# A change to a kernel

A Trainium2 kernel in raw Bass. Each change is traced through the code before it is run; then its result is given, and at the end why.

## The inputs

From the reference program:

~~~python
kernel_name = 'mk_xattn_ffn_d1_seqx_r4_f5fc03'
~~~

The reference program's inputs, by name, type and shape:

~~~text
x: float32 [8, 256, 512]
ctx_2048: float32 [8, 256, 512]
L0_xattn_Wi: float32 [1536, 16]
L0_xattn_bi: float32 [16]
L0_xattn_Wf: float32 [1536, 16]
L0_xattn_bf: float32 [16]
L0_xattn_ln_scale: float32 [512]
L0_ffn_gate_up_packed: int32 [2816, 64]
L0_ffn_gate_up_scales: float16 [4, 2816]
L0_ffn_down_packed: int32 [512, 176]
L0_ffn_down_scales: float16 [11, 512]
~~~

## The kernel

This version passes the check below. Parts that the changes do not touch are left out, as marked.

~~~python
from contextlib import ExitStack
import concourse.bass as bass
from concourse import mybir
F32 = mybir.dt.float32
F16 = mybir.dt.float16
I32 = mybir.dt.int32
ALU = mybir.AluOpType
ACT = mybir.ActivationFunctionType
AX = mybir.AxisListType
P = 128
B, S, E, NH = 8, 256, 512, 16
DH = E // NH
PAIRS = B // 2
TT = 2 * S // P
KT = E // P
HG = P // DH
I = 1408
FT = I // P
GU = 2 * FT
HALF = P // 2
GROW = GU * KT
MW = HALF // 2
QROW = GROW // 4
CHUNK = QROW * MW
OW = E // 4
BLKS = 2
UNITS = 2 * KT
PX = 1024.0
EPS_LN = 1e-5
EPS = 1e-6
FP4_SCALE = 16384.0
SIGN_MASK = 0x80008000 - (1 << 32)
MAGN_MASK = 0x0E000E00
VAR_MAX = 1e38
RSQRT_START = float(0x5F3759DF)
ROWS = DH + NH
GCOLS = 2 * DH
TDEEP = 4
SCORES_AT = tuple(2 * u + 1 for u in range(UNITS))
SCORES = {h: u for u, h in enumerate(SCORES_AT)}
EXPS = {h - 2: u for u, h in enumerate(SCORES_AT) if u}
MASKS = EXPS
VALUES = {h + 1: u for u, h in enumerate(SCORES_AT)}
READ_O = {h + 2: u for u, h in enumerate(SCORES_AT)}
ADD = {h + 2: u for u, h in enumerate(SCORES_AT)}
SQUARES = {SCORES_AT[-2] + 3: 0, SCORES_AT[-1] + 3: 1}
SPARE = 19
LATE = 2
UP_CHUNKS = 8
UP_FIRST = 3
UP_EARLY = 5
DOWN_CHUNKS = 4
WORDS_AT = {1 + 2 * i: UP_EARLY + i for i in range(UP_CHUNKS - UP_EARLY + DOWN_CHUNKS)}
CONVERT_AT = {2 * i + 2: i for i in range(UP_CHUNKS)}
class Chain:
    def __init__(self, eng, sem):
        self.eng, self.sem, self.per, self.n, self.base = eng, sem, None, 0, 0
    def start(self, p):
        if self.per is None and self.n:
            self.per = self.n
        self.base = 0 if self.per is None else p * self.per
        self.n = 0
    def inc(self, ins):
        ins.then_inc(self.sem, 1)
        self.n += 1
    def wait(self):
        self.eng.wait_ge(self.sem, self.base + self.n)
    def link(self, ins):
        self.inc(ins)
        self.wait()
def xattn_ffn(nc, x, ctx, ctxT, w_gates, b_gates, ln_scale, gu_bytes, gu_scales, dn_bytes, dn_scales, out):
# ... lines 72 to 75 left out
    negm_dram = nc.dram_tensor("negm_dram", (2 * NH, S), F32, kind="Internal").ap()
    es = ExitStack()
    with es:
        def sb(name, shape, dt=F32):
            return es.enter_context(nc.sbuf_tensor(name, shape, dt))
        def sem(name):
            return es.enter_context(nc.semaphore(name))
        ident = sb("ident", [P, P])
# ... lines 84 to 98 left out
        negm = sb("negm", [P, 4, HG, S])
        dmat = sb("dmat", [P, 2, 2, BLKS, HG // 2, P])
# ... lines 101 to 113 left out
        nm = sb("nm", [ROWS, S])
# ... lines 115 to 128 left out
        gu_words = ts[:].rearrange("p a b c -> p (a b c)").bitcast(I32)[:, 0:GROW * MW].rearrange(
            "p (o w) -> p o w", w=MW)
# ... lines 131 to 145 left out
        pf = es.enter_context(nc.psum_tensor("pf", [P, 4, 512], F32))
        pq = es.enter_context(nc.psum_tensor("pq", [P, 3, 512], F32))
        po = es.enter_context(nc.psum_tensor("po", [P, 512], F32))
        pm = pq[:, 2]
        def spare(q, h):
            if isinstance(q, int) and q == PAIRS - 1:
                return h % 2 == 1
            return h == 0 or h % 2 == 1 and h >= SPARE + (LATE if q == 0 else 0)
        def slot(q, h):
            return h - LATE if q == 0 else h
        def bank(q, h, g):
            if spare(q, h):
                return pq[:, g] if g < 3 else po[:]
            return pf[:, g]
        def bank_back(p):
            return pf[:, 3] if p == 1 else pm
        def bank_qk(p, u, half):
            return pf[:, 2 * half] if p == 0 and u % 2 else pq[:, 2 * half]
        def bank_y(p, n):
            return po[:] if n == 2 else pq[:, min(n, 2)]
        s_const = sem("s_const")
        s_ln = sem("s_ln")
        s_scales = sem("s_scales")
        s_up = sem("s_up")
        s_down = sem("s_down")
        s_dsc = sem("s_dsc")
        s_dnb = sem("s_dnb")
        s_x = sem("s_x")
        s_xg = sem("s_xg")
        s_ctx = sem("s_ctx")
# ... lines 176 to 178 left out
        s_negm = [sem(f"s_negm{i}") for i in range(4)]
# ... lines 180 to 198 left out
        v_ready = sem("v_ready")
        xT_done = sem("xT_done")
        xT_read = sem("xT_read")
        g_done = sem("g_done")
        absf_ready = sem("absf_ready")
        softp_ready = sem("softp_ready")
        nm_ready = sem("nm_ready")
        am_ready = sem("am_ready")
        back_done = sem("back_done")
        aT_ready = sem("aT_ready")
        floor_ready = sem("floor_ready")
        qk_half = sem("qk_half")
        qk_done = sem("qk_done")
        vw_ready = sem("vw_ready")
        st_done = sem("st_done")
# ... lines 214 to 245 left out
        def take_wait(eng):
            eng.sem_inc(waits_taken, 1)
        block = es.enter_context(nc.Block())
        @block.sync
        def _(sp):
            def load_ctx(p):
                if not (isinstance(p, int) and p == 0):
                    sp.wait_ge(st_done, UNITS * p)
                    take_wait(sp)
                    sp.wait_ge(v_ready, TT * p)
                sp.dma_start(ctx_sb[:], ctx_pairs[p]).then_inc(s_ctx, 16)
            def load_ctxT(p):
                if not (isinstance(p, int) and p == 0):
                    sp.wait_ge(qk_done, UNITS * p)
                for k in range(KT):
                    sp.dma_start(xT[:, KT + k].rearrange("q (b s) -> q b s", b=2), ctxT_pairs[p][:, k]
                                 ).then_inc(s_ctxT, 16)
            def load_xg(p, q):
                if p > 0:
                    sp.wait_ge(xT_done, KT * p)
                sp.dma_start(xg, x_pairs[p]).then_inc(s_xg, 16)
            def load_x(p):
                sp.dma_start(x_sb[:], x_pairs[p]).then_inc(s_x, 16)
# ... lines 269 to 276 left out
            def spread_negm(p):
                sp.wait_ge(nm_ready, p + 1)
                take_wait(sp)
                if not (isinstance(p, int) and p == 0):
                    sp.wait_ge(exp_done, 2 * UNITS * p)
                for b in range(2):
                    sp.dma_start(negm_dram[b * NH:(b + 1) * NH], nm[b * DH:b * DH + NH]).then_inc(s_nm, 16)
                sp.wait_ge(s_nm, 32 * p + 32)
                take_wait(sp)
                load_units(range(1))
                sp.wait_ge(back_done, p + 1)
                take_wait(sp)
                load_units(range(1, 4))
            def late_negm(p):
                for u in range(4, UNITS):
                    sp.wait_ge(exp_done, 2 * UNITS * p + 2 * u - 6)
                    load_units((u,))
            def load_units(units):
                for u in units:
                    hg, b = u // 2, u % 2
                    r = b * NH + hg * HG
                    sp.dma_start(negm[:, u % 4].rearrange("q h s -> q (h s)"),
                                 negm_dram[r:r + HG, :].rearrange("h s -> (h s)").partition_broadcast(P)
                                 ).then_inc(s_negm[u % 4], 16)
            def place_down():
                sp.wait_ge(gu_ready, UP_CHUNKS)
                sp.wait_ge(dn4_ready, DOWN_CHUNKS)
                sp.dma_start(dn_parts[:, :, 0], dn_fp4).then_inc(s_dnb, 16)
                sp.dma_start(dn_parts[:, :, 1], dn_scales.partition_broadcast(P)).then_inc(s_dsc, 16)
            def store(q, tiles):
                for tt in tiles:
                    sp.wait_ge(o_ready, TT * q + tt + 1)
                    sp.dma_start(out_pairs[q][:, tt], x_res[:, tt]).then_inc(s_out, 16)
                if tt == TT - 1:
                    sp.wait_ge(s_out, 16 * TT * q + 16 * TT)
                    take_wait(sp)
            def iteration(p, q, n):
                if q is not None:
                    keep_residual(q)
                if p is not None:
                    load_x(p)
                    late_negm(p)
                    if q is None:
                        load_xg(n, q)
                    if n is not None:
                        load_ctx(n)
                        load_ctxT(n)
                if n is not None and q is not None:
                    load_xg(n, q)
                if q is None:
                    place_down()
                if n is not None:
                    spread_negm(n)
                if q is not None:
                    store(q, range(TT))
            load_xg(0, None)
            sp.dma_start(w_gate[:], w_gates).then_inc(s_const, 16)
            sp.dma_start(bias_col[:], b_gates).then_inc(s_const, 16)
            load_ctxT(0)
            for half in range(2):
                sp.dma_start(gu_words[half * HALF:(half + 1) * HALF].rearrange("p o w -> p (o w)"), gu_bytes
                             ).then_inc(s_up, 16)
            sp.dma_start(sc_raw[:], gu_scales).then_inc(s_scales, 16)
            load_ctx(0)
            for half in range(2):
                sp.dma_start(dn_words[half * HALF:(half + 1) * HALF].rearrange("p o w -> p (o w)"), dn_bytes
                             ).then_inc(s_down, 16)
            sp.dma_start(ln_row[:], ln_scale.partition_broadcast(P)).then_inc(s_ln, 16)
            spread_negm(0)
            iteration(0, None, 1)
# ... lines 347 to 352 left out
        def _(pool):
            def setup():
                pool.memset(ident[:], 0.0).then_inc(const_ready, 1)
                pool.wait_ge(const_ready, 1)
                pool.affine_select(out=ident[:], in_=ident[:], compare_op=ALU.not_equal, fill=1.0, base=0,
                                   pattern=[[-1, P]], channel_multiplier=1).then_inc(const_ready, 1)
                pool.wait_ge(const_ready, 2)
                pool.memset(neghalf[:], -0.5).then_inc(const_ready, 1)
                pool.memset(v_sb[:, :, :, DH:DH + 1], 1.0).then_inc(const_ready, 1)
                pool.memset(own_rows[:], float(DH) ** -0.5).then_inc(const_ready, 1)
                pool.wait_ge(const_ready, 5)
                pool.affine_select(out=own_rows[:], in_=own_rows[:], compare_op=ALU.is_ge, fill=0.0, base=0,
                                   pattern=[[-DH, HG], [0, DH + 1]], channel_multiplier=1
                                   ).then_inc(const_ready, 1)
                pool.wait_ge(const_ready, 6)
                pool.affine_select(out=own_rows[:], in_=own_rows[:], compare_op=ALU.is_ge, fill=0.0,
                                   base=DH - 1, pattern=[[DH, HG], [0, DH + 1]], channel_multiplier=-1
                                   ).then_inc(const_ready, 1)
                pool.wait_ge(const_ready, 7)
            def rstd1(p):
                pool.wait_ge(var1_ready, p + 1)
                pool.tensor_tensor(rs[:, 0], vv[:, 0], neghalf[:, 0:TT], ALU.pow).then_inc(rstd1_ready, 1)
            def centre_v(p):
                pool.wait_ge(am_ready, 2 * p + 2)
                take_wait(pool)
                pool.wait_ge(vmean_ready, p + 1)
                pool.wait_ge(s_ctx, 16 * p + 16)
                if not (isinstance(p, int) and p == 0):
                    pool.wait_ge(pv_done, UNITS * p)
                for tt in range(TT):
                    m = vmean[:, 1, tt * NH:(tt + 1) * NH].unsqueeze(2).to_broadcast([P, NH, DH])
                    pool.tensor_tensor(v_sb[:, tt, :, 0:DH],
                                       ctx_sb[:, tt].rearrange("q (h d) -> q h d", d=DH), m, ALU.add
                                       ).then_inc(v_ready, 1)
            def mask(p, u):
                for half in range(2):
                    pool.wait_ge(exp_done, 2 * UNITS * p + 2 * u + 1 + half)
                    take_wait(pool)
                    d = dmat[:, u % 2, half].rearrange("q k h s -> q (k h) s")
                    pool.affine_select(out=d, in_=d, compare_op=ALU.is_ge, fill=0.0, base=0,
                                       pattern=[[0, HG], [1, P]], channel_multiplier=-1
                                       ).then_inc(mask_done, 1)
                hg, b = u // 2, u % 2
                if u == 0:
                    pool.wait_ge(v_ready, TT * p + TT)
                for half in range(2):
                    pool.wait_ge(mask_done, 2 * UNITS * p + 2 * u + 1 + half)
                    pool.tensor_tensor(vw[:, u % 2, 2 * half:2 * half + 2],
                                       v_sb[:, 2 * b, hg * HG + 2 * half:hg * HG + 2 * half + 2, :],
                                       dmat[:, u % 2, half, 0, :, P - 1:P].to_broadcast([P, 2, DH + 1]), ALU.mult
                                       ).then_inc(vw_ready, 1)
# ... lines 404 to 417 left out
            def norm2(p):
                pool.wait_ge(var2_ready, p + 1)
                pool.tensor_tensor(rs[:, 1], vv[:, 1], neghalf[:, 0:TT], ALU.pow).then_inc(rstd2_ready, 1)
            def sum_t(q, h):
                pool.wait_ge(t_ready, 4 * FT * q + 2 * h + 2)
                pool.wait_ge(acc_ready, 4 * FT * q + 2 * h + 2)
                acc = ffn[:, 4 + 2 * (h % 2) + h // 2 % 2]
                pool.tensor_tensor(acc, acc, ts[:, h % TDEEP, 1], ALU.add).then_inc(tsum_ready, 1)
            def gated(q, j):
                pool.wait_ge(tsum_ready, 2 * FT * q + 2 * j + 2)
                pool.wait_ge(gg_ready, FT * q + j + 1)
                pool.tensor_tensor(hT[:, j], ffn[:, 6 + j % 2], th[:, j % 2], ALU.mult
                                   ).then_inc(h_ready, 1)
            def down_scale(q, tt):
                pool.wait_ge(ss_ready, TT * q + tt + 1)
                c = slice(tt, tt + 1)
                pool.tensor_scalar(ms[:, c], ssq[:, c], 1.0 / E, EPS, ALU.mult, ALU.add).then_inc(ms_ready, 1)
                pool.wait_ge(ms_ready, TT * q + tt + 1)
                pool.tensor_tensor(yr[:, c], ms[:, c], neghalf[:, c], ALU.pow).then_inc(yr_ready, 1)
            def residual2(q, tt):
                pool.wait_ge(y_scaled, TT * q + tt + 1)
                pool.wait_ge(s_res, 16 * q + 16)
                pool.tensor_tensor(x_res[:, tt], x_res[:, tt], th[:, 1], ALU.add).then_inc(o_ready, 1)
            def iteration(p, q, n):
                for h in range(GU):
                    if h == 1 and q:
                        residual2(q - 1, TT - 1)
                    if q is not None:
                        sum_t(q, h)
                        if h % 2 == 1 and h > 1:
                            gated(q, h // 2 - 1)
                    if q == 0 and h == LATE:
                        mask(p, 0)
                    if p is not None and slot(q, h) in MASKS:
                        mask(p, MASKS[slot(q, h)])
                    if q is None and h == 14:
                        rstd1(n)
                if q is None:
                    by_ln_scale(p)
                    residual1(p)
                    norm2(p)
                    centre_v(n)
                    return
                gated(q, FT - 1)
                if n is not None:
                    rstd1(n)
                if p is not None:
                    by_ln_scale(p)
                down_scale(q, 0)
                if p is not None:
                    residual2(q, 0)
                down_scale(q, 1)
                if p is not None:
                    residual1(p)
                    residual2(q, 1)
                    norm2(p)
                down_scale(q, 2)
                if p is not None:
                    residual2(q, 2)
                if n is not None:
                    centre_v(n)
                    mask(n, 0)
                down_scale(q, 3)
            setup()
            rstd1(0)
            centre_v(0)
            mask(0, 0)
            iteration(0, None, 1)
            for p in range(1, PAIRS - 1):
                iteration(p, p - 1, p + 1)
            iteration(PAIRS - 1, PAIRS - 2, None)
            iteration(None, PAIRS - 1, None)
        @block.scalar
        def _(act):
            chain = Chain(act, act_g)
            def read_xT(p):
                for m in range(KT):
                    act.wait_ge(xT_done, KT * p + m + 1)
                    if m == 0 and not (isinstance(p, int) and p == 0):
                        act.wait_ge(qk_done, UNITS * p)
                        act.wait_ge(pv_done, UNITS * p)
                    act.activation(xT[:, m], pq[:, m % 2], ACT.Copy).then_inc(xT_read, 1)
            def norm1(p):
                act.wait_ge(nb_ready, p)
                for tt in range(TT):
                    last = act.activation(xg[:, tt], xg[:, tt], ACT.Identity, bias=nb[:, tt:tt + 1],
                                          scale=rs[:, 0, tt:tt + 1])
                last.then_inc(xn_ready, 1)
            def softplus(p):
                chain.start(p)
                act.wait_ge(absf_ready, p + 1)
                chain.link(act.activation(lf[:, 1], lf[:, 0], ACT.Exp, scale=-1.0))
                act.activation(lf[:, 2], lf[:, 1], ACT.Ln, bias=1.0).then_inc(softp_ready, 1)
            def floors(p):
                act.wait_ge(aT_ready, p + 1)
                if not (isinstance(p, int) and p == 0):
                    act.wait_ge(hvar_ready, p)
                act.activation(floor[:].rearrange("q b c h -> q c b h"),
                               bank_back(p)[:, 4 * DH:8 * DH].rearrange("q (c b h) -> q c b h", c=2, b=2)[:, :, :, 0:NH],
                               ACT.Exp).then_inc(floor_ready, 1)
                act.activation(decay[:], bank_back(p)[:, 8 * DH:10 * DH].rearrange("q (b h) -> q b h", b=2)[:, :, 0:NH], ACT.Exp
                               ).then_inc(floor_ready, 1)
            def exps(p, u, half):
                hg, b = u // 2, u % 2
                if half == 0:
                    act.wait_ge(s_negm[u % 4], 32 * p + 16 * (u // 4) + 16)
                    act.wait_ge(aT_ready, p + 1)
                    if u >= 2:
                        act.wait_ge(pv_done, UNITS * p + u - 1)
                    elif not (isinstance(p, int) and p == 0):
                        act.wait_ge(hvar_ready, p)
                for hh in range(HG // 2):
                    h = 2 * half + hh
                    bh = b * DH + hg * HG + h
                    for c in range(BLKS):
                        last = act.activation(dmat[:, u % 2, half, c, hh], negm[:, u % 4, h, c * P:(c + 1) * P],
                                              ACT.Exp, bias=aT[:, c, bh:bh + 1])
                last.then_inc(exp_done, 1)
            def read_o(p, u):
                hg, b = u // 2, u % 2
                act.wait_ge(pv_done, UNITS * p + u + 1)
                act.activation(tok[:, 2 * b:2 * b + 2, hg * HG:(hg + 1) * HG, :].rearrange(
                                   "q c h d -> q c (h d)"),
                               po[:, 0:2 * HG * (DH + 1)].rearrange("q (c n) -> q c n", c=2),
                               ACT.Copy).then_inc(o_read, 1)
# ... lines 543 to 577 left out
            def down_scaled(q, tt):
                act.wait_ge(yr_ready, TT * q + tt + 1)
                if tt > 0:
                    act.wait_ge(o_ready, TT * q + tt)
                act.activation(th[:, 1], pf[:, tt], ACT.Copy, scale=yr[:, tt:tt + 1]).then_inc(y_scaled, 1)
            def read_scales():
                act.wait_ge(s_scales, 16)
                raw = sc_raw[:].rearrange("q (g w o) -> q g w o", g=KT, w=2)
                scale = gu_scale[:].rearrange("q (g w o) -> q g w o", g=KT, w=2)
                for w, by in enumerate((1.0 / PX, 0.5 / PX)):
                    act.activation(scale[:, :, w], raw[:, :, w], ACT.Copy, scale=by).then_inc(sc_ready, 1)
            def convert(i):
                act.wait_ge(fp4_ready, i // 2 + 1)
                r = slice(i * QROW // 2, (i + 1) * QROW // 2)
                act.activation(gu_val[:].rearrange("q o g k -> q (o g) k")[:, r], gu_fp4[:, r], ACT.Copy,
                               scale=FP4_SCALE).then_inc(gu_ready, 1)
            def iteration(p, q, n):
                for h in range(GU):
                    if q is not None:
                        scale_t(q, h)
                        if q == 0 and h == 0:
                            floors(p)
                        if q == 0 and h == 1:
                            exps(p, 0, 0)
                            exps(p, 0, 1)
                    elif h in CONVERT_AT:
                        convert(CONVERT_AT[h])
                    if h == 0 and q:
                        down_scaled(q - 1, TT - 1)
                    if p is not None and slot(q, h) in READ_O:
                        read_o(p, READ_O[slot(q, h)])
                    if q is not None:
                        if h % 2 == 1 and h > 1:
                            tanh(q, h // 2 - 1)
                    if p is not None:
                        s = slot(q, h)
                        if s in EXPS:
                            exps(p, EXPS[s], 0)
                            if q is None:
                                exps(p, EXPS[s], 1)
                        if q is not None and s - 1 in EXPS:
                            exps(p, EXPS[s - 1], 1)
                        if s in SQUARES:
                            squares(p, SQUARES[s])
                if q is not None:
                    tanh(q, FT - 1)
                if n is not None:
                    norm1(n)
                if q is not None:
                    down_squares(q, 0)
                if p is not None and q is not None:
                    down_scaled(q, 0)
                if q is not None:
                    down_squares(q, 1)
                if n is not None:
                    read_xT(n)
                if p is not None and q is not None:
                    down_scaled(q, 1)
                if n is not None:
                    softplus(n)
                if q is not None:
                    down_squares(q, 2)
                if p is not None:
                    read_yT(p)
                if p is not None and q is not None:
                    down_scaled(q, 2)
                if n is not None and q is not None:
                    floors(n)
                    exps(n, 0, 0)
                    exps(n, 0, 1)
                if q is not None:
                    down_squares(q, 3)
            read_xT(0)
            read_scales()
            softplus(0)
            floors(0)
            exps(0, 0, 0)
            exps(0, 0, 1)
            iteration(0, None, 1)
            act.wait_ge(s_dnb, 16)
            for p in range(1, PAIRS - 1):
                iteration(p, p - 1, p + 1)
            iteration(PAIRS - 1, PAIRS - 2, None)
            iteration(None, PAIRS - 1, None)
        @block.tensor
        def _(pe):
            def turn_x(p):
                first = isinstance(p, int) and p <= 1
                pe.wait_ge(xn_ready, p + 1)
                if not (isinstance(p, int) and p == 0):
                    pe.wait_ge(prod_done, 2 * UNITS * p)
                    pe.wait_ge(later_ready, UNITS * p)
                if not first:
                    pe.wait_ge(t_ready, 4 * FT * (p - 1))
                for m in range(KT):
                    if m >= 2:
                        pe.wait_ge(xT_read, KT * p + m - 1)
                    for tt in range(TT):
                        last = pe.transpose(pq[:, m % 2, tt * P:(tt + 1) * P], xg[:, tt, m * P:(m + 1) * P],
                                            ident[:])
                    last.then_inc(xT_done, 1)
            def gate_sums(p):
                pe.wait_ge(xT_read, KT * (p + 1))
                pe.wait_ge(s_ctxT, 16 * KT * (p + 1))
                if isinstance(p, int) and p == 0:
                    pe.wait_ge(wg_ready, 1)
                elif not (isinstance(p, int) and p == 1):
                    pe.wait_ge(acc_ready, 4 * FT * (p - 1))
                for k in range(2 * KT):
                    for gate in range(2):
                        for b in range(2):
                            r = (2 * gate + b) * DH
                            last = pe.matmul(pm[r:r + DH, 0:S], w_gate[:, k, gate * DH:(gate + 1) * DH],
                                             xT[:, k, b * S:(b + 1) * S], start=(k == 0), stop=(k == 2 * KT - 1))
                last.then_inc(g_done, 1)
            def turn_back(p):
                pe.wait_ge(am_ready, 2 * p + 2)
                take_wait(pe)
                if p > 1:
                    pe.wait_ge(yl_ready, KT * p)
                for k in range(4):
                    pe.transpose(bank_back(p)[:, 2 * DH * k:2 * DH * k + ROWS], am[:, k // 2, k % 2 * P:(k % 2 + 1) * P],
                                 ident[0:ROWS, 0:ROWS])
                last = pe.transpose(bank_back(p)[:, 8 * DH:8 * DH + ROWS], lf[:, 0, P:S], ident[0:ROWS, 0:ROWS])
                last.then_inc(back_done, 1)
            def scores(p, q, u, hh):
                hg, b = u // 2, u % 2
                if u == 0 and hh == 0:
                    pe.wait_ge(floor_ready, 2 * p + 2)
                if hh == 0:
                    pe.wait_ge(xT_read, KT * p + hg + 1)
                    if p == 0:
                        if u > 1:
                            pe.wait_ge(prod_done, 2 * u - 2)
                    elif u > 0:
                        pe.wait_ge(prod_done, 2 * UNITS * p + 2 * u)
                    elif q is not None:
                        pe.wait_ge(t_ready, 4 * FT * q + 1)
                        pe.wait_ge(acc_ready, 4 * FT * q + 1)
                else:
                    pe.wait_ge(qk_half, UNITS * p + u + 1)
                for blk in range(BLKS):
                    t0 = b * S + blk * P
                    for half in range(2):
                        r = slice((2 * half + hh) * DH, (2 * half + hh + 1) * DH)
                        c = (blk * 2 + hh) * P
                        last = pe.matmul(bank_qk(p, u, half)[:, c:c + P], xT[r, KT + hg, t0:t0 + P],
                                         xT[r, hg, t0:t0 + P], start=True, stop=True)
                last.then_inc(qk_done if hh else qk_half, 1)
            def state_sums(p, q, u):
                hg, b = u // 2, u % 2
                pe.wait_ge(vw_ready, 2 * UNITS * p + 2 * u + 2)
                if u > 0:
                    pe.wait_ge(later_ready, UNITS * p + u)
                elif q is not None:
                    pe.wait_ge(t_ready, 4 * FT * q + 2)
                pe.matmul(pq[:, 1, 0:HG * (DH + 1)], ctx_sb[:, 2 * b, hg * P:(hg + 1) * P],
                          vw[:, u % 2].rearrange("q h d -> q (h d)"), start=True, stop=True
                          ).then_inc(st_done, 1)
            def values(p, q, u):
                hg, b = u // 2, u % 2
                if u == 0 and q is not None:
                    pe.wait_ge(acc_ready, 4 * FT * q + 2)
                if u == 0:
                    pe.wait_ge(v_ready, TT * p + TT)
                if u > 0:
                    pe.wait_ge(o_read, UNITS * p + u)
                elif not (isinstance(p, int) and p == 0):
                    pe.wait_ge(o_read, UNITS * p)
                for half in range(2):
                    pe.wait_ge(prod_done, 2 * UNITS * p + 2 * u + 1 + half)
                    for s in range(BLKS):
                        for hh in range(2):
                            h = 2 * half + hh
                            pe.matmul(po[:, (s * HG + h) * (DH + 1):(s * HG + h + 1) * (DH + 1)],
                                      dmat[:, u % 2, half, s, hh], v_sb[:, 2 * b + s, hg * HG + h],
                                      start=True, stop=True)
                pe.wait_ge(state_ready, UNITS * p + u + 1)
                pe.matmul(pq[:, 1, HG * (DH + 1):2 * HG * (DH + 1)], xT[:, hg, b * S + P:(b + 1) * S],
                          state[:, u % 2].rearrange("q h d -> q (h d)"), start=True, stop=True
                          ).then_inc(pv_done, 1)
# ... lines 759 to 774 left out
            def ffn_up(q, h):
# ... lines 776 to 789 left out
                for g in range(KT):
                    if q == 0 and h == 1 and g == 3:
                        pe.wait_ge(floor_ready, 4)
                    if spare(q, h) and (prev < 0 or not spare(q, prev)):
                        pass
# ... lines 795 to 801 left out
                    for part in range(2):
                        last = pe.matmul(bank(q, h, g), gu_val[:, h // 2 + h % 2 * FT, g], yT[:, part, g],
                                         start=(part == 0), stop=(part == 1))
                    last.then_inc(pu_done, 1)
            def down(q, tt, js):
                if tt == 0 and js[0] == 0:
# ... lines 808 to 813 left out
                    if tt == 0:
                        pe.wait_ge(h_ready, FT * q + j + 1)
                    last = pe.matmul(pf[:, tt], hT[:, j, tt * P:(tt + 1) * P], w_down[:, j],
                                     start=(j == 0), stop=(j == FT - 1))
                if js[-1] == FT - 1:
                    last.then_inc(dn_done, 1)
            def keep_busy(count):
                words = ident[:].bitcast(F16)
                for _ in range(count):
                    pe.matmul(pf[:, 3], words[:, 0:P], words.unsqueeze(1).to_broadcast([P, 2, 2 * P]),
                              start=True, stop=True)
            def iteration(p, q, n):
                for h in range(GU):
                    if q is not None:
                        ffn_up(q, h)
                    if p is not None:
                        s = slot(q, h)
                        if q is None and s in VALUES and VALUES[s] + 1 < UNITS:
                            scores(p, q, VALUES[s] + 1, 0)
                            keep_busy(6 if VALUES[s] == 0 else 3)
                        if s in VALUES:
                            values(p, q, VALUES[s])
                            if q is None and VALUES[s] + 1 < UNITS:
                                scores(p, q, VALUES[s] + 1, 1)
                                state_sums(p, q, VALUES[s] + 1)
                                keep_busy(6 if VALUES[s] == 0 else 3)
                        if s in SCORES and (q is not None or SCORES[s] == 0):
                            scores(p, q, SCORES[s], 0)
                            if q is None:
                                keep_busy(16)
                            state_sums(p, q, SCORES[s])
                            scores(p, q, SCORES[s], 1)
                if q is not None:
                    down(q, 0, range(FT))
                    down(q, 1, range(FT))
                if n is not None:
                    if q is None:
                        keep_busy(16)
                    turn_x(n)
                    gate_sums(n)
                    if q is None:
                        keep_busy(36)
                if q is not None:
                    down(q, 2, range(FT))
                if p is not None:
                    turn_y(p)
                if q is not None:
                    down(q, 3, range(FT - 3))
                if n is not None:
                    turn_back(n)
                if q is not None:
                    down(q, 3, range(FT - 3, FT))
            pe.wait_ge(const_ready, 2)
            turn_x(0)
            gate_sums(0)
            turn_back(0)
            iteration(0, None, 1)
            pe.wait_ge(gu_ready, 8)
            for p in range(1, PAIRS - 1):
                iteration(p, p - 1, p + 1)
            iteration(PAIRS - 1, PAIRS - 2, None)
            iteration(None, PAIRS - 1, None)
        @block.vector
        def _(dve):
            g1, g2, po_steps = Chain(dve, dve_g1), Chain(dve, dve_g2), Chain(dve, dve_p)
            def stats(chain, src, k, tt):
                chain.link(dve.bn_stats(bst[:, k, tt], src))
                take_wait(dve)
                chain.inc(dve.bn_aggr(mv[:, k, tt], bst[:, k, tt]))
            def norm1_sums(p, tiles=range(TT)):
                if tiles[0] == 0:
                    g1.start(p)
                    dve.wait_ge(s_xg, 16 * p + 16)
                for tt in tiles:
                    stats(g1, xg[:, tt], 0, tt)
                if tiles[-1] < TT - 1:
                    return
                g1.wait()
                dve.tensor_scalar(vv[:, 0], mv[:, 0, :, 1], EPS_LN, None, ALU.add).then_inc(var1_ready, 1)
            def shift1(p):
                dve.wait_ge(rstd1_ready, p + 1)
                dve.scalar_tensor_tensor(nb[:], mv[:, 0, :, 0], -1.0, rs[:, 0], ALU.mult, ALU.mult
                                         ).then_inc(nb_ready, 1)
            def norm1(p):
                dve.wait_ge(rstd1_ready, p + 1)
                for tt in range(TT):
                    last = dve.tensor_scalar(xg[:, tt], xg[:, tt], mv[:, 0, tt, 0:1], rs[:, 0, tt:tt + 1],
                                             ALU.subtract, ALU.mult)
                last.then_inc(xn_ready, 1)
            def v_means(p):
                dve.wait_ge(s_ctx, 16 * p + 16)
                g1.link(dve.tensor_reduce(vmean[:, 0], ctx_sb[:].rearrange("q t (h d) -> q (t h) d", d=DH),
                                       AX.X, ALU.add))
                dve.tensor_scalar(vmean[:, 1], vmean[:, 0], -1.0 / DH, None, ALU.mult).then_inc(vmean_ready, 1)
# ... lines 908 to 915 left out
            def input_rows(p):
                i = slice(2 * DH, 2 * DH + ROWS)
                g2.link(dve.tensor_scalar(gates[:, 0], pm[i, 0:S], bias_col[i], None, ALU.add))
            def scans(p):
                dve.wait_ge(softp_ready, p + 1)
                g2.link(dve.scalar_tensor_tensor(lf[:, 3], gates[:, 1], 0.0, lf[:, 2], ALU.min, ALU.subtract))
                g2.link(dve.tensor_tensor_scan(lf[:, 1], lf[:, 3], lf[:, 3], 0.0, ALU.add, ALU.min))
                ins = dve.tensor_tensor(am[:, 0], gates[:, 0], lf[:, 1], ALU.subtract)
                ins.then_inc(am_ready, 1)
                dve.wait_ge(am_ready, 2 * p + 1)
                g2.link(dve.tensor_tensor_scan(lf[:, 2], am[:, 0], am[:, 0], -3.0e38, ALU.max, ALU.max))
                if not (isinstance(p, int) and p == 0):
                    dve.wait_ge(s_nm, 32 * p)
                dve.tensor_scalar(nm[:], lf[:, 2], -1.0, None, ALU.mult).then_inc(nm_ready, 1)
                dve.wait_ge(nm_ready, p + 1)
                g2.link(dve.tensor_scalar(lf[:, 0, P:S], nm[:, P:S], nm[:, P - 1:P], None, ALU.subtract))
                dve.scalar_tensor_tensor(am[:, 1], lf[:, 2], -1.0, lf[:, 1], ALU.mult, ALU.subtract
                                         ).then_inc(am_ready, 1)
            def read_a(p):
                dve.wait_ge(back_done, p + 1)
                dve.tensor_copy(aT[:], bank_back(p)[:, 0:4 * DH].rearrange("q (c n) -> q c n", c=2)[:, :, 0:ROWS]
                                ).then_inc(aT_ready, 1)
# ... lines 938 to 946 left out
            def keep_state(p, u):
                dve.wait_ge(st_done, UNITS * p + u + 1)
                dve.tensor_tensor(state[:, u % 2], pq[:, 1, 0:HG * (DH + 1)].rearrange(
                    "q (h d) -> q h d", h=HG), own_rows[:], ALU.mult).then_inc(state_ready, 1)
            def later_part(p, u):
                hg, b = u // 2, u % 2
                dve.wait_ge(pv_done, UNITS * p + u + 1)
                if u == 0:
                    dve.wait_ge(floor_ready, 2 * p + 2)
                dve.tensor_tensor(later[:, u % 2], pq[:, 1, HG * (DH + 1):2 * HG * (DH + 1)].rearrange(
                                      "q (h d) -> q h d", h=HG),
                                  decay[:, b, hg * HG:(hg + 1) * HG].unsqueeze(2).to_broadcast(
                                      [P, HG, DH + 1]), ALU.mult).then_inc(later_ready, 1)
            def add_later(p, u):
                hg, b = u // 2, u % 2
                dve.wait_ge(o_read, UNITS * p + u + 1)
                dve.wait_ge(later_ready, UNITS * p + u + 1)
                o = tok[:, 2 * b + 1, hg * HG:(hg + 1) * HG, :]
                dve.tensor_tensor(o, o, later[:, u % 2], ALU.add).then_inc(o_whole, 1)
            def head_sums(p):
                po_steps.start(p)
                dve.wait_ge(osq_ready, 2 * p + 2)
                po_steps.inc(dve.tensor_reduce(hn[:, 0], osq, AX.X, ALU.add))
# ... lines 970 to 1034 left out
            def gate(q, j):
                dve.wait_ge(th_ready, FT * q + j + 1)
                dve.scalar_tensor_tensor(th[:, j % 2], th[:, j % 2], 1.0, ffn[:, 4 + j % 2],
                                         ALU.add, ALU.mult).then_inc(gg_ready, 1)
# ... lines 1039 to 1044 left out
            def step(ins):
                ins.then_inc(dve_w, 1)
                own[0] += 1
                dve.wait_ge(dve_w, own[0])
            def decode(words, dst, side):
                a, b = (bits[:, k * CHUNK:(k + 1) * CHUNK].rearrange("q (o w) -> q o w", w=MW) for k in range(2))
                step(dve.tensor_scalar(a, words, shifts[:, side:side + 1], None, ALU.logical_shift_left))
                step(dve.tensor_scalar(b, a, 3, MAGN_MASK, ALU.logical_shift_right, ALU.bitwise_and))
                step(dve.scalar_tensor_tensor(dst, a, SIGN_MASK, b, ALU.bitwise_and, ALU.bitwise_or))
            def gate_weights():
                dve.wait_ge(s_const, 16 * 2)
                dve.tensor_tensor(w_gate[:, KT:2 * KT], w_gate[:, KT:2 * KT], w_gate[:, 2 * KT:3 * KT],
                                  ALU.add).then_inc(wg_ready, 1)
            def decode_up(i):
                if i == 0:
                    dve.wait_ge(const_ready, 7)
                    dve.wait_ge(s_up, 32)
                r = slice(i // 2 * QROW, (i // 2 + 1) * QROW)
                decode(gu_words[:, r], gu_bits[:, r, i % 2], i % 2)
                if i % 2 == 1:
                    dve.sem_inc(fp4_ready, 1)
            def decode_down(i):
                if i == 0:
                    dve.wait_ge(s_down, 32)
# ... lines 1069 to 1077 left out
            def iteration(p, q, n):
                for h in range(GU):
# ... lines 1080 to 1091 left out
                        i = WORDS_AT[h]
                        decode_up(i) if i < UP_CHUNKS else decode_down(i - UP_CHUNKS)
                    if p is not None and s in VALUES:
                        later_part(p, VALUES[s])
                    if p is not None and s in ADD:
                        add_later(p, ADD[s])
                    if q is None and 11 <= h < 11 + TT:
                        norm1_sums(n, (h - 11,))
                    if q is None and h == 11 + TT:
                        shift1(n)
                if q is None:
                    head_sums(p)
                    head_scale(p)
                    norm2_sums(p)
                    gate_rows(n)
# ... lines 1107 to 1146 left out
                decode_up(i)
            gate_rows(0)
            input_rows(0)
            v_means(0)
            scans(0)
            read_a(0)
            for i in range(UP_FIRST, UP_EARLY):
                decode_up(i)
            iteration(0, None, 1)
            dve.wait_ge(sc_ready, 2)
            for p in range(1, PAIRS - 1):
                iteration(p, p - 1, p + 1)
            iteration(PAIRS - 1, PAIRS - 2, None)
            iteration(None, PAIRS - 1, None)
_INS = ["x", "ctx_2048", "ctx_T", "gate_weights", "gate_biases", "L0_xattn_ln_scale",
        "gate_up_bytes", "gate_up_scales", "down_bytes", "L0_ffn_down_scales"]
def kernel(**inputs):
# ... lines 1164 to 1183 left out
    for name in _INS:
        a = _np.ascontiguousarray(inputs[name])
        arrays[f"in_{name}"] = a
        args.append(nc.dram_tensor(f"in_{name}", a.shape, _mybir.dt.from_np(a.dtype), kind="ExternalInput").ap())
    args.append(nc.dram_tensor("out_0", (B, S, E), F32, kind="ExternalOutput").ap())
# ... lines 1189 to 1192 left out
~~~

## The check

Each version is built for the chip and then run in the instruction-level simulator with its race detector on. The run must end, and the outputs must be finite and agree with the reference within bounds. A version can fail by a data race, a semaphore race, a deadlock, NaN or inf, wrong values, a read of memory that it has not written, or a refusal by the build. The simulator fills memory that was never written with NaN and refuses most reads of bytes that still belong to an earlier tile.

## Change 1, to the kernel above

~~~diff
--- before.py
+++ after.py
@@ -47,8 +47,8 @@
 SPARE = 19
 LATE = 2
 UP_CHUNKS = 8
-UP_FIRST = 3
-UP_EARLY = 5
+UP_FIRST = 4
+UP_EARLY = 4
 DOWN_CHUNKS = 4
 WORDS_AT = {1 + 2 * i: UP_EARLY + i for i in range(UP_CHUNKS - UP_EARLY + DOWN_CHUNKS)}
 CONVERT_AT = {2 * i + 2: i for i in range(UP_CHUNKS)}
@@ -158,7 +158,7 @@
                 return pq[:, g] if g < 3 else po[:]
             return pf[:, g]
         def bank_back(p):
-            return pf[:, 3] if p == 1 else pm
+            return pf[:, 0] if p == 0 else pf[:, 3] if p == 1 else pm
         def bank_qk(p, u, half):
             return pf[:, 2 * half] if p == 0 and u % 2 else pq[:, 2 * half]
         def bank_y(p, n):
@@ -166,7 +166,7 @@
         s_const = sem("s_const")
         s_ln = sem("s_ln")
         s_scales = sem("s_scales")
-        s_up = sem("s_up")
+        s_up = [sem(f"s_up{i}") for i in range(2)]
         s_down = sem("s_down")
         s_dsc = sem("s_dsc")
         s_dnb = sem("s_dnb")
@@ -204,6 +204,7 @@
         softp_ready = sem("softp_ready")
         nm_ready = sem("nm_ready")
         am_ready = sem("am_ready")
+        bc_done = sem("bc_done")
         back_done = sem("back_done")
         aT_ready = sem("aT_ready")
         floor_ready = sem("floor_ready")
@@ -283,7 +284,8 @@
                     sp.dma_start(negm_dram[b * NH:(b + 1) * NH], nm[b * DH:b * DH + NH]).then_inc(s_nm, 16)
                 sp.wait_ge(s_nm, 32 * p + 32)
                 take_wait(sp)
-                load_units(range(1))
+                if not (isinstance(p, int) and p == 0):
+                    load_units(range(1))
                 sp.wait_ge(back_done, p + 1)
                 take_wait(sp)
                 load_units(range(1, 4))
@@ -316,8 +318,6 @@
                 if p is not None:
                     load_x(p)
                     late_negm(p)
-                    if q is None:
-                        load_xg(n, q)
                     if n is not None:
                         load_ctx(n)
                         load_ctxT(n)
@@ -329,15 +329,21 @@
                     spread_negm(n)
                 if q is not None:
                     store(q, range(TT))
+            def load_gu(part):
+                rows = slice(part * GROW // 2, (part + 1) * GROW // 2)
+                cols = slice(part * GROW * MW // 2, (part + 1) * GROW * MW // 2)
+                for half in range(2):
+                    sp.dma_start(gu_words[half * HALF:(half + 1) * HALF, rows].rearrange("p o w -> p (o w)"),
+                                 gu_bytes[:, cols]).then_inc(s_up[part], 16)
             load_xg(0, None)
             sp.dma_start(w_gate[:], w_gates).then_inc(s_const, 16)
             sp.dma_start(bias_col[:], b_gates).then_inc(s_const, 16)
+            load_gu(0)
             load_ctxT(0)
-            for half in range(2):
-                sp.dma_start(gu_words[half * HALF:(half + 1) * HALF].rearrange("p o w -> p (o w)"), gu_bytes
-                             ).then_inc(s_up, 16)
+            load_ctx(0)
+            load_gu(1)
+            load_xg(1, None)
             sp.dma_start(sc_raw[:], gu_scales).then_inc(s_scales, 16)
-            load_ctx(0)
             for half in range(2):
                 sp.dma_start(dn_words[half * HALF:(half + 1) * HALF].rearrange("p o w -> p (o w)"), dn_bytes
                              ).then_inc(s_down, 16)
@@ -372,14 +378,14 @@
             def rstd1(p):
                 pool.wait_ge(var1_ready, p + 1)
                 pool.tensor_tensor(rs[:, 0], vv[:, 0], neghalf[:, 0:TT], ALU.pow).then_inc(rstd1_ready, 1)
-            def centre_v(p):
+            def centre_v(p, tiles=range(TT)):
                 pool.wait_ge(am_ready, 2 * p + 2)
                 take_wait(pool)
                 pool.wait_ge(vmean_ready, p + 1)
                 pool.wait_ge(s_ctx, 16 * p + 16)
                 if not (isinstance(p, int) and p == 0):
                     pool.wait_ge(pv_done, UNITS * p)
-                for tt in range(TT):
+                for tt in tiles:
                     m = vmean[:, 1, tt * NH:(tt + 1) * NH].unsqueeze(2).to_broadcast([P, NH, DH])
                     pool.tensor_tensor(v_sb[:, tt, :, 0:DH],
                                        ctx_sb[:, tt].rearrange("q (h d) -> q h d", d=DH), m, ALU.add
@@ -393,7 +399,9 @@
                                        pattern=[[0, HG], [1, P]], channel_multiplier=-1
                                        ).then_inc(mask_done, 1)
                 hg, b = u // 2, u % 2
-                if u == 0:
+                if p == 0 and u < 2:
+                    pool.wait_ge(v_ready, 2 * u + 2)
+                elif u == 0:
                     pool.wait_ge(v_ready, TT * p + TT)
                 for half in range(2):
                     pool.wait_ge(mask_done, 2 * UNITS * p + 2 * u + 1 + half)
@@ -442,12 +450,12 @@
                 for h in range(GU):
                     if h == 1 and q:
                         residual2(q - 1, TT - 1)
+                    if q == 0 and h == LATE - 1:
+                        mask(p, 0)
                     if q is not None:
                         sum_t(q, h)
                         if h % 2 == 1 and h > 1:
                             gated(q, h // 2 - 1)
-                    if q == 0 and h == LATE:
-                        mask(p, 0)
                     if p is not None and slot(q, h) in MASKS:
                         mask(p, MASKS[slot(q, h)])
                     if q is None and h == 14:
@@ -480,8 +488,9 @@
                 down_scale(q, 3)
             setup()
             rstd1(0)
-            centre_v(0)
+            centre_v(0, range(2))
             mask(0, 0)
+            centre_v(0, range(2, TT))
             iteration(0, None, 1)
             for p in range(1, PAIRS - 1):
                 iteration(p, p - 1, p + 1)
@@ -519,8 +528,12 @@
                                ).then_inc(floor_ready, 1)
             def exps(p, u, half):
                 hg, b = u // 2, u % 2
+                if p == 0 and u == 0:
+                    act.wait_ge(bc_done, half + 1)
+                elif half == 0:
+                    spread = 2 * p + u // 4 + 1 - (u % 4 == 0)
+                    act.wait_ge(s_negm[u % 4], 16 * spread)
                 if half == 0:
-                    act.wait_ge(s_negm[u % 4], 32 * p + 16 * (u // 4) + 16)
                     act.wait_ge(aT_ready, p + 1)
                     if u >= 2:
                         act.wait_ge(pv_done, UNITS * p + u - 1)
@@ -529,8 +542,9 @@
                 for hh in range(HG // 2):
                     h = 2 * half + hh
                     bh = b * DH + hg * HG + h
+                    m = pf[:, 2 * half + 1, hh * S:(hh + 1) * S] if p == 0 and u == 0 else negm[:, u % 4, h]
                     for c in range(BLKS):
-                        last = act.activation(dmat[:, u % 2, half, c, hh], negm[:, u % 4, h, c * P:(c + 1) * P],
+                        last = act.activation(dmat[:, u % 2, half, c, hh], m[:, c * P:(c + 1) * P],
                                               ACT.Exp, bias=aT[:, c, bh:bh + 1])
                 last.then_inc(exp_done, 1)
             def read_o(p, u):
@@ -650,9 +664,9 @@
             read_xT(0)
             read_scales()
             softplus(0)
-            floors(0)
             exps(0, 0, 0)
             exps(0, 0, 1)
+            floors(0)
             iteration(0, None, 1)
             act.wait_ge(s_dnb, 16)
             for p in range(1, PAIRS - 1):
@@ -702,7 +716,9 @@
                 last.then_inc(back_done, 1)
             def scores(p, q, u, hh):
                 hg, b = u // 2, u % 2
-                if u == 0 and hh == 0:
+                if p == 0 and u == 1 and hh == 0:
+                    pe.wait_ge(floor_ready, 2)
+                if p > 0 and u == 0 and hh == 0:
                     pe.wait_ge(floor_ready, 2 * p + 2)
                 if hh == 0:
                     pe.wait_ge(xT_read, KT * p + hg + 1)
@@ -738,7 +754,9 @@
                 hg, b = u // 2, u % 2
                 if u == 0 and q is not None:
                     pe.wait_ge(acc_ready, 4 * FT * q + 2)
-                if u == 0:
+                if p == 0 and u < 2:
+                    pe.wait_ge(v_ready, 2 * u + 2)
+                elif u == 0:
                     pe.wait_ge(v_ready, TT * p + TT)
                 if u > 0:
                     pe.wait_ge(o_read, UNITS * p + u)
@@ -817,10 +835,18 @@
                                      start=(j == 0), stop=(j == FT - 1))
                 if js[-1] == FT - 1:
                     last.then_inc(dn_done, 1)
-            def keep_busy(count):
+            def spread_first(half):
+                if half == 0:
+                    pe.wait_ge(nm_ready, 1)
+                for hh in range(2):
+                    r = 2 * half + hh
+                    last = pe.matmul(pf[:, 2 * half + 1, hh * S:(hh + 1) * S],
+                                     ident[0:ROWS, r:r + 1].to_broadcast([ROWS, P]), nm[:], start=True, stop=True)
+                last.then_inc(bc_done, 1)
+            def keep_busy(count, dst=None):
                 words = ident[:].bitcast(F16)
                 for _ in range(count):
-                    pe.matmul(pf[:, 3], words[:, 0:P], words.unsqueeze(1).to_broadcast([P, 2, 2 * P]),
+                    pe.matmul(pf[:, 3] if dst is None else dst, words[:, 0:P], words.unsqueeze(1).to_broadcast([P, 2, 2 * P]),
                               start=True, stop=True)
             def iteration(p, q, n):
                 for h in range(GU):
@@ -830,7 +856,10 @@
                         s = slot(q, h)
                         if q is None and s in VALUES and VALUES[s] + 1 < UNITS:
                             scores(p, q, VALUES[s] + 1, 0)
-                            keep_busy(6 if VALUES[s] == 0 else 3)
+                            if VALUES[s] == 0:
+                                keep_busy(6, po[:])
+                            else:
+                                keep_busy(3)
                         if s in VALUES:
                             values(p, q, VALUES[s])
                             if q is None and VALUES[s] + 1 < UNITS:
@@ -840,7 +869,7 @@
                         if s in SCORES and (q is not None or SCORES[s] == 0):
                             scores(p, q, SCORES[s], 0)
                             if q is None:
-                                keep_busy(16)
+                                keep_busy(8, po[:])
                             state_sums(p, q, SCORES[s])
                             scores(p, q, SCORES[s], 1)
                 if q is not None:
@@ -866,7 +895,10 @@
             pe.wait_ge(const_ready, 2)
             turn_x(0)
             gate_sums(0)
+            keep_busy(24, po[:])
+            spread_first(0)
             turn_back(0)
+            spread_first(1)
             iteration(0, None, 1)
             pe.wait_ge(gu_ready, 8)
             for p in range(1, PAIRS - 1):
@@ -1058,7 +1090,9 @@
             def decode_up(i):
                 if i == 0:
                     dve.wait_ge(const_ready, 7)
-                    dve.wait_ge(s_up, 32)
+                    dve.wait_ge(s_up[0], 32)
+                if i == UP_CHUNKS // 2:
+                    dve.wait_ge(s_up[1], 32)
                 r = slice(i // 2 * QROW, (i // 2 + 1) * QROW)
                 decode(gu_words[:, r], gu_bits[:, r, i % 2], i % 2)
                 if i % 2 == 1:
@@ -1095,9 +1129,7 @@
                         later_part(p, VALUES[s])
                     if p is not None and s in ADD:
                         add_later(p, ADD[s])
-                    if q is None and 11 <= h < 11 + TT:
-                        norm1_sums(n, (h - 11,))
-                    if q is None and h == 11 + TT:
+                    if q is None and h == 15:
                         shift1(n)
                 if q is None:
                     head_sums(p)
@@ -1150,8 +1182,7 @@
             v_means(0)
             scans(0)
             read_a(0)
-            for i in range(UP_FIRST, UP_EARLY):
-                decode_up(i)
+            norm1_sums(1)
             iteration(0, None, 1)
             dve.wait_ge(sc_ready, 2)
             for p in range(1, PAIRS - 1):
~~~

### Trace

1. Hunks in order.
   - UP_FIRST goes 3 to 4 and UP_EARLY 5 to 4, so WORDS_AT changes.
   - `bank_back(0)` becomes `pf[:, 0]`.
   - `s_up` becomes two semaphores, and `bc_done` is new.
   - `spread_negm(0)` drops the load of unit 0 (`negm` slot 0).
   - The pair 1 load of `xg` moves from the iteration to the prologue.
   - The gu load is split in two by row range, and `load_ctx(0)` moves up.
   - `centre_v` takes tiles, and the `v_ready` waits for p == 0 in `mask` and `values` become 2 and 4.
   - `mask(1, 0)` moves to h == 1, before `sum_t`.
   - `exps(0, 0, .)` reads `pf` banks 1 and 3, and the `s_negm` counts change.
   - `floors(0)` moves after those exps. The `floor_ready` wait moves from scores u = 0 to u = 1 for p == 0.
   - `spread_first` is new, and some `keep_busy` calls target `po`.
   - DVE waits `s_up[0]` and `s_up[1]`, and `norm1_sums(1)` moves to the prologue.

2. Chunk numbering. WORDS_AT is `{1:4, 3:5, 5:6, 7:7, 9:8, ... 15:11}`, so the loop covers chunks 4 to 11. The prologue loop header is left out; the printed `decode_up(i)` before `gate_rows(0)` belongs with UP_FIRST, giving 0 to 3. Does `convert(i)` starve? `convert(6)` at h = 14 needs `fp4_ready` 4, which comes from chunk 7 at h = 7. `convert(4)` at h = 10 needs 3, from chunk 5 at h = 3. All arrive.

3. Gu split. GROW = 22·4 = 88 and MW = 32. Part 0 covers rows 0..43 and columns 0..1407; part 1 covers rows 44..87 and columns 1408..2815. Chunk i reads rows from `i // 2 * 22`: chunks 0..3 stay below row 44, and chunk 4 starts at 44 after `dve.wait_ge(s_up[1], 32)`. Each semaphore receives two increments of 16 and is waited at the full 32, as the Trainium skill's DMA page requires for completion.

4. Prologue `load_xg(1, None)`. SP waits `xT_done` 4. Could that close a cycle? `turn_x(0)` needs `xn_ready`, from DVE, which needs `s_xg` 16 and `rstd1`. The printed DVE waits on DMAs for prologue work before `norm1_sums(1)` name, besides `s_xg` 16, `s_up[0]`, `s_const` and `s_ctx`, all issued earlier on SP. ACT waits `s_scales` only after `read_xT(0)`, which needs the same `xT_done` 4. No cycle.

5. Is `xg` overwritten while in use? `xT_done` 4 rides on the last transpose that reads it, and matmuls complete in program order. `xg` is a view whose definition is left out. Prologue DMAs into `gu_words`, `dn_words`, `sc_raw` and `ctx_sb` already ran beside pair 0's `xg`, and the old load was live from `exp_done` 8 to the end of the iteration, while `dn_words` and the converts were in use. The printed lines show no buffer confined to the newly covered interval.

6. `norm1_sums(1)`. Chain g1 in pair 0 counts 8 from stats and 1 from `v_means(0)`. `start(1)` comes after `v_means(0)`, so `per` = 9 and `base` = 9. It overwrites `mv[:, 0]`, `vv[:, 0]` and `bst`. The old `mv` reader is `norm1(0)`, whose `xn_ready` leads to `xT_done`, the DMA and `s_xg` 32, which is waited. The old `vv` reader is `rstd1(0)`, whose result `norm1(0)` waited for. `shift1` at h == 15 equals the old 11 + TT, and Pool's `rstd1(1)` sits at h == 14. Ordered.

7. `spread_first`. The output is 256 columns in one bank, the stationary operand is `ident` column r broadcast to 128, and the moving operand is `nm[:]` on 48 partitions. The result is `nm[r, s]` on every partition, with r = 2·half + hh. For u = 0, b = 0 and hg = 0, the old DMA brought rows 0..3 of `nm`, the same heads. The two matmuls in a bank both have start=True; the second clears bits, not data, as the Trainium skill's PSUM page says. Both groups are single matmuls, so no partial sum is lost.

8. Do rows 16..31 of `nm` hold NaN that 0·NaN would spread? `gate_sums` fills all 32 rows per gate and batch, `input_rows` takes all 48 rows, and `nm` is written on all 48. The host padding is left out. No unwritten byte is read. PE waits `nm_ready` 1 and `const_ready` 2. The overwrite of `nm` in `scans(1)` follows `g_done` 2, later on PE, assuming `gate_rows` waits for it; that body is left out.

9. Readers of `pf` 1 and 3. ACT waits `bc_done` half + 1. The first later writer is `keep_busy(6)` on `pf[:, 3]` at h == 2, after `values(0)`. Before it, `state_sums(0, None, 0)` waits `vw_ready` 2; Pool's vw follows both `exp_done` waits, so both ACT reads are over. The `keep_busy(8, po[:])` and `keep_busy(6, po[:])` calls precede `values(0)`, the first producer that `read_o` consumes. `pf` 1 has no printed writer in the attention of pair 0: `bank_qk` takes `pf` 0 and 2.

10. `pf` 0 as `bank_back(0)`. `turn_back(0)` writes it; DVE `read_a` then ACT `floors` read it. `scores(0, None, 1, 0)` writes it next, after `pe.wait_ge(floor_ready, 2)`, and floors waited `aT_ready`. Both readers are covered. ACT reads of banks 1 and 3 beside these are in other banks.

11. Removed wait for scores u = 0. It writes `pq` 0 and `pq` 2. `pq` 0's reader `read_xT` is covered by `xT_read` 4 in `gate_sums`. `pq` 2, the gate sums, was read by `gate_rows(0)` and `input_rows(0)`; `turn_back(0)` waited `am_ready` 2, which follows those chained reads. `decay` is still guarded by `floor_ready` in `later_part`. Closed.

12. `s_negm` counts. Slot 0 receives u = 4 of pair 0 (16), u = 0 of pair 1 (32), u = 4 (48). The formula gives (0,4) 1, (1,0) 2, (1,4) 3. Slots 1..3 give 2p + 1 and 2p + 2. Each next load follows an `exp_done` wait, so two loads of one slot are never in flight together.

13. V tiles. Unit 0 uses tiles 0 and 1 with `v_ready` 2; unit 1 uses 2 and 3 with 4. Pool issues tiles 2 and 3 after `mask(0, 0)`, which depends on exps, and those depend on PE and DVE prologue work that waits for no `v_ready`. SP's `load_ctx(1)` still waits 4. The extra `take_wait` only increments; no wait on that count is printed.

14. `mask(1, 0)` at h == 1, before `sum_t(0, 1)`. It needs `exp_done` 18 from ACT after `scale_t(0, 1)`. `ffn_up(0, 1)` needs `floor_ready` 4, from `floors(1)` at h = 0. `scale_t` is left out; with `ts` four deep, nothing printed ties h = 1 to `tsum` of h = 1. `sum_t(0, 0)` was already issued. Closed on the printed lines.

15. Weighing. No printed line yields a failure. The riskiest new access is scores and `keep_busy` rewriting `pf` 0 and 3 after the broadcast and back transposes. It is closed by `pe.wait_ge(floor_ready, 2)` and by `vw_ready` 2 in `state_sums`. Remaining doubt lies in the aliasing of `xg` and in left-out waits. The forecast is a pass.

Verdict before the run: it passes the check (chance of passing: 85 in 100).

### Result

The version passed the check. It also gave the right result on a Trainium2 chip.

## Why change 1 passed

A near version failed with a semaphore race:

~~~text
SemaphoreRace: DVE (I-5103) waits for semaphore $103 s_up >= 32, which can be met by SP (I-55) (incremented it to 16), SP (I-56) (incremented it to 32) and also by SP (I-62) (incremented it to 48), SP (I-63) (incremented it to 64): on hardware the wait may pass after either.
~~~

From that version to this one:

~~~diff
--- before.py
+++ after.py
@@ -167,5 +167,5 @@
         s_ln = sem("s_ln")
         s_scales = sem("s_scales")
-        s_up = sem("s_up")
+        s_up = [sem(f"s_up{i}") for i in range(2)]
         s_down = sem("s_down")
         s_dsc = sem("s_dsc")
@@ -335,5 +335,5 @@
                 for half in range(2):
                     sp.dma_start(gu_words[half * HALF:(half + 1) * HALF, rows].rearrange("p o w -> p (o w)"),
-                                 gu_bytes[:, cols]).then_inc(s_up, 16)
+                                 gu_bytes[:, cols]).then_inc(s_up[part], 16)
             load_xg(0, None)
             sp.dma_start(w_gate[:], w_gates).then_inc(s_const, 16)
@@ -1091,7 +1091,7 @@
                 if i == 0:
                     dve.wait_ge(const_ready, 7)
-                    dve.wait_ge(s_up, 32)
+                    dve.wait_ge(s_up[0], 32)
                 if i == UP_CHUNKS // 2:
-                    dve.wait_ge(s_up, 64)
+                    dve.wait_ge(s_up[1], 32)
                 r = slice(i // 2 * QROW, (i // 2 + 1) * QROW)
                 decode(gu_words[:, r], gu_bits[:, r, i % 2], i % 2)
~~~

The easiest place to break was the split load. `load_gu(0)` and `load_gu(1)` put four DMAs in flight on SP, and nothing waits on the gu loads between them. Each increments by 16. Here `.then_inc(s_up[part], 16)` gives each half its own semaphore with exactly two increments. So `dve.wait_ge(s_up[0], 32)` can be met only by both DMAs of rows 0 to 43, and `dve.wait_ge(s_up[1], 32)` only by those of rows 44 to 87. Chunks 0 to 3 read below row 44, and chunk 4 starts at 44.

The near version put all four on one `s_up`. Its message says DVE I-5103's wait for 32 can be met by SP I-55 and I-56, and also by I-62 and I-63. These are the increments of part 0 and part 1: the four DMAs of `load_ctxT(0)` and the one of `load_ctx(0)` fill I-57 to I-61 between them. Its wait for 64 needed all four, and the message does not name it. The rule comes from the message. The Trainium skill's DMA page agrees: engine completions of a later DMA sharing a semaphore can fill an earlier one's count, and completion is not FIFO. Stale words on a chip for the near version: not run.

The PSUM reuse is closed in the code by `pe.wait_ge(floor_ready, 2)` for `pf[:, 0]`, and by the `vw_ready` wait in `state_sums` for banks 1 and 3.

The trace in hindsight. The forecast was right. Step 3 decided it: four DMAs, two semaphores, 2 · 16 = 32 each, with the row border at 44. It did not spell out the hazard of one shared semaphore. Steps 9 and 10 closed the bank reuse and step 12 the slot counts; the counts 16, 32, 48 for slot 0 recompute correctly.

Steps 5, 6, 8 and 14 rested partly on left-out lines: the aliasing of `xg`, the chain count of 9 if `gate_rows` adds nothing to g1, the padding rows and waits in `gate_rows`, and `scale_t`. The pass leaves no race reported there in the simulator; the separate chip run gave the right result.

To carry over. When one load is split into parts that are awaited separately while all are in flight, check that each wait's semaphore gets increments only from the DMAs it counts, or from others ordered after the wait or after the counted increments, and that the row border matches the first chunk behind each wait.
